# A change to a kernel

A Trainium2 kernel in Tile for eight cores. Each change is traced through the code before it is run; then its result is given, and at the end why.

## The inputs

From the reference program:

~~~python
kernel_name = 'mk_adaln_ffn_d2_seqx_r4_095542'
~~~

The reference program's inputs, by name, type and shape, before any split over the cores:

~~~text
x: bfloat16 [2, 1024, 256]
cond_1024: bfloat16 [2, 256]
L0_cond_weight: bfloat16 [256, 256]
L0_ffn_W_in: bfloat16 [256, 1024]
L0_ffn_b_in: bfloat16 [1024]
L0_ffn_W_out: bfloat16 [1024, 256]
L0_ffn_b_out: bfloat16 [256]
L1_cond_W_f: bfloat16 [256, 256]
L1_cond_b_f: bfloat16 [256]
L1_cond_W_i: bfloat16 [256, 256]
L1_cond_b_i: bfloat16 [256]
L1_cond_W_h: bfloat16 [256, 256]
L1_cond_b_h: bfloat16 [256]
L1_ffn_gate_weight: bfloat16 [8, 256]
L1_ffn_shared_gate_up: bfloat16 [1876, 256]
L1_ffn_shared_down: bfloat16 [256, 938]
L1_ffn_experts_gate_up: bfloat16 [8, 1876, 256]
L1_ffn_experts_down: bfloat16 [8, 256, 938]
~~~

## The kernel

This version passes the check below.

~~~python
import numpy as np
import concourse.bass as bass
import concourse.tile as tile
from concourse import mybir
from concourse.masks import make_identity
from concourse.kernels.custom_comms.mesh import tile_mesh_allgather_device, tile_mesh_alltoall_device
F32 = mybir.dt.float32
BF = mybir.dt.bfloat16
FP = mybir.dt.float16
I16 = mybir.dt.int16
I8 = mybir.dt.int8
U32 = mybir.dt.uint32
AL = mybir.AluOpType
AF = mybir.ActivationFunctionType
AX = mybir.AxisListType
GROUPS = [list(range(8))]
ALL8 = ("core_a", "core_b", "hbm")
XS = 64.0
FT = 118
FS = [118] * 7 + [112]
def input_shard_spec():
    return {
        "x": ("core_a", ("core_b", "hbm"), None),
        "cond_1024": ("core_a", None),
        "L0_ffn_W_in": (None, ALL8),
        "L0_ffn_W_out": (ALL8, None),
        "L1_ffn_experts_gate_up": (ALL8, None, None),
        "L1_ffn_experts_down": (ALL8, None, None),
    }
def kernel(tc, ins, outs):
    nc = tc.nc
    V, S, P, T, G = nc.vector, nc.scalar, nc.sync, nc.tensor, nc.gpsimd
    out = outs[0]
    with (
        tc.sbuf_pool(name="w", bufs=1) as w,
        tc.sbuf_pool(name="rot", bufs=3) as rot,
        tc.psum_pool(name="gb", bufs=4) as pg,
        tc.psum_pool(name="mid", bufs=2) as pmid,
        tc.psum_pool(name="tr", bufs=2) as ptr,
    ):
        def trp(dt=BF):
            return ptr.tile([128, 2048 // mybir.dt.size(dt)], dt, name="trp", tag="tr")
        def midp():
            return pmid.tile([128, 2, 256], F32, name="midp", tag="mid")
        def bank():
            return pg.tile([128, 512], F32, name="bank", tag="gb")
        def gather(dst, src, pat, stream=None):
            tile_mesh_allgather_device(tc, dst, src, pat, replica_groups=GROUPS, stream=stream)
        NS = mybir.DependencyInfo(mybir.DependencyClass.NoSync, mybir.DependencyReason.DATA)
        def after(a, b):
            tc.add_manual_dep(a.ins, b.ins.name, NS, reason="order")
        ET = mybir.EngineType
        order = tc.manual_schedule(engines={ET.PE, ET.Activation, ET.DVE})
        order.__enter__()
        h0b = w.tile([128, 2], BF, name="h0b")
        with nc.allow_non_contiguous_dma(reason="256 values"):
            P.dma_start(out=h0b[:], in_=ins["cond_1024"].rearrange("b (c p) -> p (b c)", p=128))
        w0 = w.tile([128, 2, 256], BF, name="w0")
        S.dma_start(out=w0[:], in_=ins["L0_cond_weight"].rearrange("(c p) o -> p c o", p=128))
        xn = w.tile([128, 2, 256], BF, name="xn")
        P.dma_start(out=xn[:], in_=ins["x"].rearrange("b (k p) d -> p (b k) d", p=128))
        win = w.tile([128, 2, 128], BF, name="win")
        S.dma_start(out=win[:], in_=ins["L0_ffn_W_in"].rearrange("(c p) f -> p c f", p=128))
        wout = w.tile([128, 256], BF, name="wout")
        P.dma_start(out=wout[:], in_=ins["L0_ffn_W_out"][:, :])
        idb = w.tile([128, 128], BF, name="idb")
        make_identity(nc, idb[:])
        ones = w.tile([128, 256], BF, name="ones")
        V.memset(ones[:], 1.0)
        brow = w.tile([128, 2048], BF, name="brow")
        V.memzero(brow[:])
        P.dma_start(out=brow[0:1, 0:1024], in_=ins["L0_ffn_b_in"][:].unsqueeze(0))
        for k, nm in enumerate(["L0_ffn_b_out", "L1_cond_b_f", "L1_cond_b_i", "L1_cond_b_h"]):
            P.dma_start(out=brow[0:1, 1024 + 256 * k : 1280 + 256 * k], in_=ins[nm][:].unsqueeze(0))
        egu = ins["L1_ffn_experts_gate_up"]
        edn = ins["L1_ffn_experts_down"]
        gun = w.tile([128, 2, 8, 256], BF, name="gun")
        def load_gu(h):
            P.dma_start(
                out=gun[:FT, h, 0:7, :],
                in_=egu[0, 938 * h : 938 * h + 826, :].rearrange("(j p) d -> p j d", p=FT),
            )
            P.dma_start(out=gun[:112, h, 7, :], in_=egu[0, 938 * h + 826 : 938 * h + 938, :])
        load_gu(0)
        wg3 = w.tile([128, 3, 2, 256], BF, name="wg3")
        for k, nm in enumerate(["L1_cond_W_f", "L1_cond_W_i", "L1_cond_W_h"]):
            P.dma_start(out=wg3[:, k], in_=ins[nm].rearrange("(c p) d -> p c d", p=128))
        gwn = w.tile([8, 256], BF, name="gwn")
        P.dma_start(out=gwn[:], in_=ins["L1_ffn_gate_weight"][:, :])
        pid_p = P.partition_id()
        sgu = ins["L1_ffn_shared_gate_up"]
        sdn = ins["L1_ffn_shared_down"]
        mtab = np.ones((8, 128, 2), np.float32)
        mtab[0:6, FT - 1, 0] = 0.0
        mtab[[0, 3, 4, 7], :, 1] = 0.0
        mt_d = nc.inline_tensor(mtab, name="rank_tab")
        mt = w.tile([128, 2], F32, name="mt")
        P.dma_start(out=mt[:], in_=mt_d[bass.ds(pid_p, 1), :, :].rearrange("a p c -> (a p) c"))
        off = pid_p * (FT - 1) + (pid_p // 7)
        sgn = w.tile([128, 2, 256], BF, name="sgn")
        sdnn = w.tile([128, 2, FT], BF, name="sdnn")
        dnn = w.tile([128, 2, 938], BF, name="dnn")
        def hold(*ts):
            for t in ts:
                V.memset(t, 0.0)
        def late_loads():
            hold(gun[0:1, 1, 0, 0:1], gun[0:1, 1, 7, 0:1])
            load_gu(1)
        def later_loads():
            hold(sgn[0:1, 0, 0:1], sgn[0:1, 1, 0:1], sdnn[0:1, 0, 0:1], dnn[0:1, 0, 0:1])
            for h in range(2):
                P.dma_start(out=sgn[:FT, h, :], in_=sgu[bass.ds(off + 938 * h, FT), :])
            P.dma_start(out=sdnn[:], in_=sdn[:, bass.ds(off, FT)].rearrange("(c p) i -> p c i", p=128))
            P.dma_start(out=dnn[:], in_=edn[0].rearrange("(c p) i -> p c i", p=128))
        zer = w.tile([128, 256], F32, name="zer")
        V.memset(zer[:], 0.0)
        nhalf = w.tile([128, 2], F32, name="nhalf")
        V.memset(nhalf[:], -0.5)
        m1 = w.tile([128, 4], F32, name="m1")
        V.memset(m1[:], 1e-8)
        m2 = w.tile([128, 8], F32, name="m2")
        V.memset(m2[:], 1e-8)
        thk = w.tile([128, 3, 2, 5], F32, name="thk")
        V.memset(thk[:, 0:2], 1.0)
        V.memset(thk[:, 2], 0.0)
        pid_v = V.partition_id()
        bat = V.snap(pid_v // 4)
        jj = V.snap(pid_v % 4)
        cb = V.snap((pid_v // 2) % 2)
        idf = w.tile([128, 128], F32, name="idf")
        V.tensor_copy(out=idf[:], in_=idb[:])
        idh = w.tile([128, 128], FP, name="idh")
        V.tensor_copy(out=idh[:], in_=idb[:])
        NB = 2.0**-26
        e0 = V.snap(cb * 192)
        r0 = V.snap(64 - cb * 64)
        wsS = w.tile([128, 5], F32, name="wsS")
        wsD = w.tile([128, 3], F32, name="wsD")
        ff = w.tile([128, 4], F32, name="ff")
        mn1 = w.tile([128, 2], F32, name="mn1")
        ebase = w.tile([128, 8], F32, name="ebase")
        V.memset(ebase[:], float(np.e))
        iota8 = w.tile([128, 8], F32, name="iota8")
        G.iota(iota8[:], [[1, 8]], base=0, channel_multiplier=0, allow_small_or_imprecise_dtypes=True)
        S.preload_act_table(AF.Gelu)
        def warm(n):
            pwm = trp(F32)
            for _ in range(n):
                T.matmul(pwm[:, 0:256], lhsT=ones[:, 0:128], rhs=ones[:], start=True, stop=True)
        warm(11)
        w0q = w.tile([128, 2, 256], BF, name="w0q")
        S.activation(out=w0q[:], in_=w0[:], func=AF.Square)
        h0 = w.tile([128, 2], F32, name="h0")
        V.tensor_copy(out=h0[:], in_=h0b[:])
        wy = w.tile([128, 2, 256], FP, name="wy")
        for c in range(2):
            V.tensor_scalar(out=wy[:, c], in0=w0[:, c], scalar1=h0[:, c : c + 1], scalar2=None, op0=AL.mult)
        h0q = w.tile([128, 2], BF, name="h0q")
        V.tensor_tensor(out=h0q[:], in0=h0[:], in1=h0[:], op=AL.mult)
        px = trp()
        for c in range(2):
            for k in range(2):
                T.transpose(px[:, c * 256 + k * 128 : c * 256 + (k + 1) * 128], xn[:, k, c * 128 : (c + 1) * 128], idb[:])
        xT = w.tile([128, 2, 256], BF, name="xT")
        V.tensor_copy(out=xT[:], in_=px[:, 0:512].rearrange("p (c t) -> p c t", c=2))
        pw = trp()
        for c in range(2):
            T.transpose(pw[:, c * 128 : (c + 1) * 128], win[:, c], idb[:])
        def quant_rows(src, nm):
            aw = w.tile([128, 1], F32, name=nm + "aw")
            V.tensor_reduce(out=aw[:], in_=src, axis=AX.X, op=AL.max, apply_absolute_value=True)
            V.tensor_scalar(out=aw[:], in0=aw[:], scalar1=1e-8, scalar2=None, op0=AL.max)
            rw = w.tile([128, 1], F32, name=nm + "rw")
            V.reciprocal(out=rw[:], in_=aw[:])
            V.tensor_scalar(out=rw[:], in0=rw[:], scalar1=127.0, scalar2=None, op0=AL.mult)
            return src, aw, rw
        def quant_int(src, aw, rw, nm):
            q = w.tile([128, 256], I8, name=nm + "q")
            S.activation(out=q[:], in_=src, func=AF.Copy, scale=rw[:])
            return q, aw, nm
        def dequant_w(q, aw, nm):
            ws = w.tile([128, 256], FP, name=nm + "ws")
            V.tensor_scalar(out=ws[:], in0=q[:], scalar1=aw[:], scalar2=XS / 127.0, op0=AL.mult, op1=AL.mult)
            return ws
        wi3 = quant_rows(pw[:, 0:256], "wi")
        ss = trp(F32)
        for o in range(2):
            for c in range(2):
                T.matmul(ss[:, o : o + 1], lhsT=w0q[:, c, o * 128 : (o + 1) * 128], rhs=h0q[:, c : c + 1], start=(c == 0), stop=(c == 1))
        xc = [midp()[:, 0], midp()[:, 0]]
        for o in range(2):
            for c in range(2):
                T.matmul(xc[o], lhsT=wy[:, c, o * 128 : (o + 1) * 128], rhs=xT[:, c], start=(c == 0), stop=(c == 1))
        sse = w.tile([128, 2], F32, name="sse")
        V.tensor_scalar(out=sse[:], in0=ss[:, 0:2], scalar1=256e-8, scalar2=None, op0=AL.add)
        dd = w.tile([128, 2], F32, name="dd")
        G.tensor_tensor(out=dd[:], in0=sse[:], in1=nhalf[:], op=AL.pow)
        mx = w.tile([128, 2], F32, name="mx")
        for o in range(2):
            V.tensor_reduce(out=mx[:, o : o + 1], in_=xc[o], axis=AX.X, op=AL.max, apply_absolute_value=True)
        V.tensor_tensor(out=m1[:, 0:2], in0=mx[:], in1=dd[:], op=AL.mult)
        def max_gather(m, n, nm):
            ga = w.tile([128, 8, n], F32, name=nm + "g")
            gather(ga[:], m[:], "R p f -> S p R f")
            return ga
        def max_finish(ga, nm, between=None):
            gm = w.tile([128, 1], F32, name=nm + "m")
            V.tensor_reduce(out=gm[:], in_=ga[:].rearrange("p r f -> p (r f)"), axis=AX.X, op=AL.max)
            if between:
                between()
            pb = trp(F32)
            T.transpose(pb[:, 0:128], gm[:].to_broadcast([128, 128]), idf[:])
            am = w.tile([128, 1], F32, name=nm + "a")
            V.tensor_reduce(out=am[:], in_=pb[:, 0:128], axis=AX.X, op=AL.max)
            rc = w.tile([128, 1], F32, name=nm + "r")
            V.reciprocal(out=rc[:], in_=am[:])
            return am, rc
        gax = max_gather(m1, 4, "gx")
        wiT = dequant_w(*quant_int(*wi3, "wi"))
        wT = w.tile([128, 2, 2, 1056], BF, name="wT")
        wD = w.tile([128, 9, 256], BF, name="wD")
        def fillp(alt):
            return pg.tile([128, 1024], BF, name="fillp", tag="gb") if alt else trp()
        def wt_unit(h, c, eng, alt=False):
            pt = fillp(alt)
            for j in range(8):
                T.transpose(pt[:, j * FT : j * FT + FS[j]], gun[: FS[j], h, j, c * 128 : (c + 1) * 128], idb[: FS[j], : FS[j]])
            if eng is None:
                return lambda: S.copy(out=wT[:, c, h, 0:938], in_=pt[:, 0:938])
            elif eng is S:
                S.copy(out=wT[:, c, h, 0:938], in_=pt[:, 0:938])
            else:
                V.tensor_copy(out=wT[:, c, h, 0:938], in_=pt[:, 0:938])
        def dn_unit(a, alt=False):
            pt = fillp(alt)
            n = 4 if a == 0 else 3
            for jx in range(4):
                j = 4 * a + jx
                for c in range(2):
                    T.transpose(pt[: FS[j], jx * 256 + c * 128 : jx * 256 + (c + 1) * 128], dnn[:, c, j * FT : j * FT + FS[j]], idb[:])
            S.copy(out=wD[:FT, 4 * a : 4 * a + n, :], in_=pt[:FT, 0 : n * 256].rearrange("p (j d) -> p j d", j=n))
            if a:
                S.copy(out=wD[:112, 7, :], in_=pt[:112, 768:1024])
        def sh_unit():
            pt = trp()
            for h in range(2):
                for c in range(2):
                    T.transpose(pt[:, (c * 2 + h) * 128 : (c * 2 + h) * 128 + FT], sgn[:FT, h, c * 128 : (c + 1) * 128], idb[:FT, :FT])
            S.copy(out=wT[:, :, :, 938:1056], in_=pt[:, 0:512].rearrange("p (c h f) -> p c h f", c=2, h=2)[:, :, :, 0:FT])
            pt = trp()
            for c in range(2):
                T.transpose(pt[:FT, c * 128 : (c + 1) * 128], sdnn[:, c, :], idb[:])
            S.activation(out=wD[:FT, 8, :], in_=pt[:FT, 0:256], func=AF.Copy, scale=mt[:FT, 0:1])
        def sq(acc, src):
            junk = rot.tile([128, 1056], BF, name="junk", tag="junk")
            n = int(np.prod(src.shape[1:]))
            o = junk[:, 0:n]
            if len(src.shape) == 3:
                o = o.rearrange("p (a b) -> p a b", a=src.shape[1])
            elif len(src.shape) == 4:
                o = o.rearrange("p (a b c) -> p a b c", a=src.shape[1], b=src.shape[2])
            S.activation(out=o, in_=src, func=AF.Square, accum_out=acc)
        pas = [bank() for _ in range(4)]
        def bias_in(f):
            T.matmul(pas[f // 2][:, f % 2 * 256 : f % 2 * 256 + 256], lhsT=brow[:, f * 128 : (f + 1) * 128], rhs=ones[:], start=(f % 2 == 0), stop=False, skip_group_check=True)
        wt_unit(0, 0, S)
        pw2 = trp(FP)
        for c in range(2):
            T.transpose(pw2[:, c * 128 : (c + 1) * 128], wiT[:, c * 128 : (c + 1) * 128], idh[:])
        wiq = w.tile([128, 256], FP, name="wiq")
        V.tensor_copy(out=wiq[:], in_=pw2[:, 0:256])
        wiG = w.tile([128, 8, 256], FP, name="wiG")
        gather(wiG[:], wiq[:], "R p f -> S p R f", stream="wi")
        wo3 = quant_int(*quant_rows(wout[:], "wo"), "wo")
        wgT = w.tile([128, 3, 2, 256], BF, name="wgT")
        def gate_w(k, eng):
            pt = trp()
            for c in range(2):
                for h in range(2):
                    T.transpose(pt[:, c * 256 + h * 128 : c * 256 + (h + 1) * 128], wg3[:, k, h, c * 128 : (c + 1) * 128], idb[:])
            src = pt[:, 0:512].rearrange("p (c t) -> p c t", c=2)
            if eng is S:
                S.activation(out=wgT[:, k], in_=src, func=AF.Copy, scale=XS)
            else:
                V.tensor_scalar(out=wgT[:, k], in0=src, scalar1=XS, scalar2=None, op0=AL.mult)
        for f in range(8):
            bias_in(f)
        ddq = w.tile([128, 2], F32, name="ddq")
        V.tensor_scalar(out=ddq[:], in0=dd[:], scalar1=32767.0, scalar2=None, op0=AL.mult)
        woG = w.tile([128, 8, 256], FP, name="woG")
        def send_wo():
            woq = dequant_w(*wo3)
            gather(woG[:], woq[:], "R p f -> S p R f", stream="wo")
        amx, rcx = max_finish(gax, "gx", send_wo)
        ev01 = wt_unit(0, 1, None)
        xq = w.tile([128, 2, 256], I16, name="xq")
        xs = w.tile([128, 2, 256], FP, name="xs")
        dd1 = w.tile([128, 1], F32, name="dd1")
        V.tensor_tensor(out=dd1[:], in0=ddq[:, 1:2], in1=rcx[:], op=AL.mult)
        S.activation(out=xq[:, 1], in_=xc[1], func=AF.Copy, scale=dd1[:])
        ev01()
        V.tensor_scalar(out=xq[:, 0], in0=xc[0], scalar1=ddq[:, 0:1], scalar2=rcx[:], op0=AL.mult, op1=AL.mult)
        for c in range(2):
            V.tensor_scalar(out=xs[:, c], in0=xq[:, c], scalar1=amx[:], scalar2=1.0 / (32767.0 * XS), op0=AL.mult, op1=AL.mult)
        late_loads()
        hid = w.tile([128, 8, 256], F32, name="hid")
        for k in range(4):
            for c in range(2):
                for i in range(2):
                    T.matmul(pas[k][:, i * 256 : (i + 1) * 256], lhsT=wiG[:, 2 * k + i, c * 128 : (c + 1) * 128], rhs=xs[:, c], start=False, stop=(c == 1), skip_group_check=True)
            last_gelu = S.activation(out=hid[:, 2 * k : 2 * k + 2, :], in_=pas[k][:].rearrange("p (a b) -> p a b", a=2), func=AF.Gelu)
            V.tensor_reduce(out=m2[:, k : k + 1], in_=hid[:, 2 * k : 2 * k + 2, :], axis=AX.XY, op=AL.max, apply_absolute_value=True)
        x1p = [midp()[:, 0], midp()[:, 0]]
        for c in range(2):
            T.matmul(x1p[c], lhsT=idb[:], rhs=xT[:, c], start=True, stop=False, skip_group_check=True)
            T.matmul(x1p[c], lhsT=brow[:, 1024 + c * 128 : 1024 + (c + 1) * 128], rhs=ones[:], start=False, stop=False, skip_group_check=True)
        ld = S.preload_act_table(AF.Sigmoid)
        after(ld, last_gelu)
        gah = max_gather(m2, 8, "gh")
        gwT = w.tile([128, 2, 8], F32, name="gwT")
        pt = trp()
        for c in range(2):
            T.transpose(pt[:, c * 8 : c * 8 + 8], gwn[:, c * 128 : (c + 1) * 128], idb[0:8, 0:8])
        V.tensor_copy(out=gwT[:], in_=pt[:, 0:16].rearrange("p (c e) -> p c e", c=2))
        gate_w(0, V)
        gate_w(1, V)
        gate_w(2, S)
        amh, rch = max_finish(gah, "gh", later_loads)
        tgt = [bank()[:].rearrange("p (c t) -> p c t", c=2) for _ in range(3)]
        for k in range(3):
            for h in range(2):
                T.matmul(tgt[k][:, h], lhsT=brow[:, 1280 + 256 * k + h * 128 : 1280 + 256 * k + (h + 1) * 128], rhs=ones[:], start=(h == 0), stop=False, skip_group_check=True)
        hq = w.tile([128, 8, 256], I16, name="hq")
        hs = w.tile([128, 8, 256], FP, name="hs")
        s_h = w.tile([128, 1], F32, name="s_h")
        S.activation(out=s_h[:], in_=rch[:], func=AF.Copy, scale=32767.0)
        def quant(k, eng):
            sl = slice(2 * k, 2 * k + 2)
            if eng is S:
                S.activation(out=hq[:, sl], in_=hid[:, sl], func=AF.Copy, scale=s_h[:])
            else:
                eng.tensor_scalar(out=hq[:, sl], in0=hid[:, sl], scalar1=rch[:], scalar2=32767.0, op0=AL.mult, op1=AL.mult)
        def dequant(k, eng):
            sl = slice(2 * k, 2 * k + 2)
            if True:
                eng.tensor_scalar(out=hs[:, sl], in0=hq[:, sl], scalar1=amh[:], scalar2=1.0 / (32767.0 * XS), op0=AL.mult, op1=AL.mult)
        def ffn_out(k, last):
            for f in (2 * k, 2 * k + 1):
                for c in range(2):
                    T.matmul(x1p[c], lhsT=woG[:, f, c * 128 : (c + 1) * 128], rhs=hs[:, f], start=False, stop=(last and f % 2 == 1), skip_group_check=True)
        quant(0, V)
        quant(1, S)
        dequant(0, V)
        ffn_out(0, False)
        quant(3, S)
        quant(2, V)
        dequant(1, V)
        ffn_out(1, False)
        dequant(2, V)
        ffn_out(2, False)
        dequant(3, V)
        ffn_out(3, True)
        sq(wsS[:, 0:1], wT[:, 0, 0, 0:938])
        x1h = w.tile([128, 2, 256], FP, name="x1h")
        V.tensor_scalar(out=x1h[:, 0], in0=x1p[0], scalar1=1.0 / XS, scalar2=None, op0=AL.mult)
        S.activation(out=x1h[:, 1], in_=x1p[1], func=AF.Copy, scale=1.0 / XS)
        sq(wsS[:, 1:2], wT[:, 1, 0, 0:938])
        for c in range(2):
            V.tensor_reduce(out=mn1[:, c : c + 1], in_=x1p[c], axis=AX.X, op=AL.min, apply_absolute_value=True)
        V.tensor_tensor(out=mn1[:, 0:1], in0=mn1[:, 0:1], in1=mn1[:, 1:2], op=AL.min)
        V.tensor_scalar(out=ff[:, 3:4], in0=mn1[:, 0:1], scalar1=-1.0, scalar2=None, op0=AL.mult)
        for k in range(3):
            if k == 1:
                x1g = w.tile([128, 8, 2, 256], BF, name="x1g")
                x1n = w.tile([128, 2, 256], BF, name="x1n")
                px1 = trp(FP)
                for t in range(2):
                    for c in range(2):
                        T.transpose(px1[:, t * 256 + c * 128 : t * 256 + (c + 1) * 128], x1h[:, c, t * 128 : (t + 1) * 128], idh[:])
                V.tensor_scalar(out=x1n[:], in0=px1[:, 0:512].rearrange("p (c t) -> p c t", c=2), scalar1=XS, scalar2=None, op0=AL.mult)
                gather(x1g[:], x1n[:], "R p c t -> S p R c t", stream="x1")
            for c in range(2):
                for h in range(2):
                    T.matmul(tgt[k][:, h], lhsT=wgT[:, k, c, h * 128 : (h + 1) * 128], rhs=x1h[:, c], start=False, stop=(c == 1), skip_group_check=True)
        f32t = lambda nm: w.tile([128, 2, 256], F32, name=nm)
        fg, ig, gs, f2, ic, lg, rr, aa, nn, gx, cx, Ph = [f32t(n) for n in ("fg", "ig", "gs", "f2", "ic", "lgn", "rr", "aa", "nn", "gx", "cx", "Ph")]
        Sx = w.tile([128, 2, 257], F32, name="Sx")
        G.memset(Sx[:, :, 256:257], 1.0)
        a1 = S.activation(out=fg[:], in_=tgt[0], func=AF.Sigmoid)
        a2 = S.activation(out=ig[:], in_=tgt[1], func=AF.Sigmoid)
        ld2 = S.preload_act_table_set("natural_log_exp_and_others")
        for h in range(2):
            V.scalar_tensor_tensor(out=gs[:, h], in0=fg[:, h], scalar=1e-8, in1=ig[:, h], op0=AL.add, op1=AL.add)
        for h in range(2):
            S.activation(out=lg[:, h], in_=gs[:, h], func=AF.Ln)
            last_exp = S.activation(out=rr[:, h], in_=lg[:, h], func=AF.Exp, scale=-1.0)
        for h in range(2):
            V.scalar_tensor_tensor(out=f2[:, h], in0=gs[:, h], scalar=1e-8, in1=fg[:, h], op0=AL.mult, op1=AL.add)
        V.tensor_tensor(out=ic[:], in0=tgt[2], in1=ig[:], op=AL.mult)
        QC = w.tile([128, 2, 2], F32, name="QC")
        for h in range(2):
            V.tensor_tensor(out=aa[:, h], in0=f2[:, h], in1=rr[:, h], op=AL.mult)
            G.tensor_tensor(out=nn[:, h], in0=ic[:, h], in1=rr[:, h], op=AL.mult)
            V.tensor_tensor_scan(out=Sx[:, h, 255::-1], data0=aa[:, h, ::-1], data1=zer[:], initial=1.0, op0=AL.mult, op1=AL.add)
        V.tensor_copy(out=QC[:, 0, :], in_=Sx[:, :, 0])
        for h in range(2):
            V.tensor_tensor_scan(out=gx[:, h], data0=nn[:, h], data1=aa[:, h], initial=0.0, op0=AL.add, op1=AL.mult)
        V.tensor_copy(out=QC[:, 1, :], in_=gx[:, :, 255])
        rq = w.tile([128, 8, 2, 2], F32, name="rq")
        gather(rq[:], QC[:], "R p k h -> S p R k h")
        for h in range(2):
            G.tensor_tensor(out=cx[:, h], in0=gx[:, h], in1=Sx[:, h, 1:257], op=AL.mult)
            V.tensor_tensor_scan(out=Ph[:, h], data0=aa[:, h], data1=zer[:], initial=h0[:, h : h + 1], op0=AL.mult, op1=AL.add)
        wt_unit(1, 0, S, True)
        wt_unit(1, 1, S, True)
        sh_unit()
        dn_unit(0, True)
        dn_unit(1)
        S.preload_act_table(AF.Silu)
        for c in range(2):
            sq(wsS[:, 2 + c : 3 + c], wT[:, c, 1, 0:938])
        for c in range(2):
            sq(wsD[:, c : c + 1], dnn[:, c])
        sq(wsS[:, 4:5], wT[:, :, :, 938:1056])
        sq(wsD[:, 2:3], sdnn[:])
        warm(4)
        qv = lambda k, h: rq[:, bass.ds(bat * 4, 4), k, h]
        for h in range(2):
            V.tensor_tensor_scan(out=thk[:, 0, h, 3::-1], data0=rq[:, bass.ds(bat * 4, 4), 0, h][:, ::-1], data1=zer[:, 0:4], initial=1.0, op0=AL.mult, op1=AL.add)
        tC = w.tile([128, 2, 4], F32, name="tC")
        V.tensor_tensor(out=tC[:], in0=thk[:, 0, :, 1:5], in1=rq[:, bass.ds(bat * 4, 4), 1, :].rearrange("p j h -> p h j"), op=AL.mult)
        for h in range(2):
            V.tensor_tensor_scan(out=thk[:, 1, h, 1:5], data0=qv(0, h), data1=zer[:, 0:4], initial=1.0, op0=AL.mult, op1=AL.add)
        for h in range(2):
            V.tensor_tensor_scan(out=thk[:, 2, h, 1:5], data0=tC[:, h], data1=zer[:, 0:4], initial=0.0, op0=AL.add, op1=AL.add)
        sel = w.tile([128, 3, 2], F32, name="sel")
        V.tensor_copy(out=sel[:, 0], in_=thk[:, 0, :, bass.ds(jj + 1, 1)].rearrange("p h a -> p (h a)"))
        V.tensor_copy(out=sel[:, 1:3], in_=thk[:, 1:3, :, bass.ds(jj, 1)].rearrange("p k h a -> p k (h a)"))
        tm = w.tile([128, 2, 64], F32, name="tm")
        st0 = w.tile([128, 2, 64], BF, name="st0")
        x32e = w.tile([128, 2, 2, 64], F32, name="x32e")
        for h in range(2):
            V.tensor_scalar(out=tm[:, h], in0=cx[:, h, bass.ds(e0, 64)], scalar1=sel[:, 0, h : h + 1], scalar2=sel[:, 2, h : h + 1], op0=AL.mult, op1=AL.add)
        for h in range(2):
            V.scalar_tensor_tensor(out=st0[:, h], in0=Ph[:, h, bass.ds(e0, 64)], scalar=sel[:, 1, h : h + 1], in1=tm[:, h], op0=AL.mult, op1=AL.add)
        xg0 = w.tile([128, 8, 2, 64], BF, name="xg0")
        gather(xg0[:], st0[:], "R p c t -> S p R c t", stream="x0")
        for h in range(2):
            for r in range(2):
                V.scalar_tensor_tensor(out=x32e[:, h, r], in0=Ph[:, h, bass.ds(e0, 64)], scalar=sel[:, 1, h : h + 1], in1=tm[:, h], op0=AL.mult, op1=AL.add)
        cws = [w.tile([128, 8, 1], F32, name=f"cg{q}") for q in range(3)]
        def routing(q, xq32, stream):
            pl = trp(F32)
            for c in range(2):
                T.matmul(pl[:, 0:8], lhsT=xq32(c), rhs=gwT[:, c], start=(c == 0), stop=(c == 1))
            lgt = w.tile([128, 8], F32, name=f"lgt{q}")
            V.tensor_copy(out=lgt[:], in_=pl[:, 0:8])
            mx8 = w.tile([128, 8], F32, name=f"mx8{q}")
            V.max(out=mx8[:], in_=lgt[:])
            ee = w.tile([128, 8], F32, name=f"ee{q}")
            zz = w.tile([128, 1], F32, name=f"zz{q}")
            dl = w.tile([128, 8], F32, name=f"dl{q}")
            V.tensor_scalar(out=dl[:], in0=mx8[:], scalar1=mx8[:, 0:1], scalar2=None, op0=AL.subtract)
            G.tensor_tensor(out=ee[:], in0=ebase[:], in1=dl[:], op=AL.pow)
            mi8 = w.tile([128, 8], U32, name=f"mi8{q}")
            V.max_index(out=mi8[:], in_max=mx8[:], in_values=lgt[:])
            mif = w.tile([128, 2], F32, name=f"mif{q}")
            V.tensor_copy(out=mif[:], in_=mi8[:, 0:2])
            den = w.tile([128, 1], F32, name=f"den{q}")
            def finish():
                V.tensor_reduce(out=zz[:], in_=ee[:], axis=AX.X, op=AL.add)
                V.tensor_tensor(out=den[:], in0=ee[:, 0:1], in1=ee[:, 1:2], op=AL.add)
                V.scalar_tensor_tensor(out=den[:], in0=zz[:], scalar=1e-8, in1=den[:], op0=AL.mult, op1=AL.add)
                V.reciprocal(out=den[:], in_=den[:])
            def finish2():
                wt = w.tile([128, 2], F32, name=f"wt{q}")
                V.tensor_scalar(out=wt[:], in0=ee[:, 0:2], scalar1=den[:], scalar2=None, op0=AL.mult)
                o1 = w.tile([128, 8], F32, name=f"o1{q}")
                o2 = w.tile([128, 8], F32, name=f"o2{q}")
                V.tensor_scalar(out=o1[:], in0=iota8[:], scalar1=mif[:, 0:1], scalar2=wt[:, 0:1], op0=AL.is_equal, op1=AL.mult)
                V.tensor_scalar(out=o2[:], in0=iota8[:], scalar1=mif[:, 1:2], scalar2=wt[:, 1:2], op0=AL.is_equal, op1=AL.mult)
                cw = w.tile([128, 8, 1], F32, name=f"cw{q}")
                V.tensor_tensor(out=cw[:, :, 0], in0=o1[:], in1=o2[:], op=AL.add)
                tile_mesh_alltoall_device(tc, cws[q][:], cw[:], replica_groups=GROUPS, stream=stream)
            return finish, finish2
        routing_finish = routing(2, lambda c: x32e[:, c].rearrange("p r t -> p (r t)"), "cw")
        warm(6)
        x2f = w.tile([128, 2, 256], F32, name="x2f")
        tmf = w.tile([128, 2, 256], F32, name="tmf")
        def far_x2(h):
            V.tensor_scalar(out=tmf[:, h], in0=cx[:, h], scalar1=sel[:, 0, h : h + 1], scalar2=sel[:, 2, h : h + 1], op0=AL.mult, op1=AL.add)
            V.scalar_tensor_tensor(out=x2f[:, h], in0=Ph[:, h], scalar=sel[:, 1, h : h + 1], in1=tmf[:, h], op0=AL.mult, op1=AL.add)
        mf = w.tile([128, 2], F32, name="mf")
        def far_max():
            V.tensor_reduce(out=mf[:, 0:1], in_=x2f[:, :, bass.ds(r0, 192)], axis=AX.XY, op=AL.max, apply_absolute_value=True)
            V.tensor_reduce(out=mf[:, 1:2], in_=x2f[:, :, bass.ds(e0, 64)], axis=AX.XY, op=AL.max, apply_absolute_value=True)
        def far_max2():
            V.tensor_scalar(out=ff[:, 0:1], in0=mf[:, 1:2], scalar1=mt[:, 1:2], scalar2=mf[:, 0:1], op0=AL.mult, op1=AL.max)
            V.tensor_reduce(out=ff[:, 1:2], in_=wsS[:], axis=AX.X, op=AL.add)
            V.tensor_reduce(out=ff[:, 2:3], in_=wsD[:], axis=AX.X, op=AL.add)
            gather(fgl[:], ff[:], "R p f -> S p R f", stream="fl")
        def evict_rows(o, n, rows, base):
            for k in range(n):
                for p0, p1, b, t0 in rows[k]:
                    (P if k % 2 else S).dma_start(out=out[b, t0 : t0 + p1 - p0, :], in_=o[p0:p1, k])
        def moe_compute(xr, n, cgs, hooks={}):
            N = n * 128
            accS = [ptr.tile([128, 2, 256], F32, name="accS", tag="tr") for _ in range(n // 2)]
            accE = [midp() for _ in range(n // 2)]
            shb = rot.tile([128, 4, 256], F32, name="shb", tag="shb")
            def down(f, h):
                sz = FT if f == 8 else FS[f]
                for k in range(n):
                    acc = (accS if f == 8 else accE)[k // 2]
                    T.matmul(acc[:, k % 2], lhsT=h[:sz, k * 128 : (k + 1) * 128], rhs=wD[:sz, f, :], start=(f == 8 or (f == 0 and k % 2 == 0)), stop=(f == 8 or f == 7), skip_group_check=True)
                if f == 8:
                    for a in range(n // 2):
                        S.copy(out=shb[:, 2 * a : 2 * a + 2], in_=accS[a][:])
            prev = None
            for f in [8] + list(range(8)):
                sz = FT if f == 8 else FS[f]
                f0 = f * FT if f < 8 else 938
                gu = [bank(), bank()]
                for h in range(2):
                    for c in range(2):
                        T.matmul(gu[h][:sz, :N], lhsT=wT[:, c, h, f0 : f0 + sz], rhs=xr[c], start=(c == 0), stop=(c == 1))
                sg = rot.tile([128, 512], BF, name="sg", tag="sg")
                S.activation(out=sg[:sz, :N], in_=gu[0][:sz, :N], func=AF.Silu)
                hh = rot.tile([128, 512], BF, name="hh", tag="hh")
                V.tensor_tensor(out=hh[:sz, :N], in0=gu[1][:sz, :N], in1=sg[:sz, :N], op=AL.mult)
                if f in hooks:
                    hooks[f]()
                if prev is not None:
                    down(*prev)
                prev = (f, hh)
            down(*prev)
            y = rot.tile([128, 4, 256], BF, name="y", tag="y")
            for k in range(n):
                V.scalar_tensor_tensor(out=y[:, k], in0=accE[k // 2][:, k % 2], scalar=cgs[k], in1=shb[:, k], op0=AL.mult, op1=AL.add)
            return y
        def moe_return(y, n, resid, rows, extra=None):
            m = n // 2
            zgs = []
            for q in range(2):
                ya = rot.tile([128, 8, 32 * m], BF, name="ya", tag="ya")
                tile_mesh_alltoall_device(tc, ya[:], y[:, m * q : m * q + m].rearrange("p k f -> p (k f)").rearrange("p (s f) -> p s f", s=8), replica_groups=GROUPS, stream=f"r{q}")
                z = rot.tile([128, 32 * m], BF, name="z", tag="z")
                with nc.allow_low_precision(reason="final output precision"):
                    V.tensor_reduce(out=z[:], in_=ya[:].rearrange("p r f -> p f r"), axis=AX.X, op=AL.add)
                zg = rot.tile([128, 8, 32 * m], BF, name="zg", tag="zg")
                gather(zg[:], z[:], "R p f -> S p R f", stream=f"r{q}")
                zgs.append(zg)
            if extra:
                extra()
            o = rot.tile([128, 4, 256], BF, name="o", tag="o")
            for k in range(n):
                zv = zgs[k // m][:].rearrange("p s f -> p (s f)").rearrange("p (k d) -> p k d", k=m)
                for p0, p1, ap in resid[k]:
                    V.tensor_tensor(out=o[p0:p1, k], in0=zv[p0:p1, k % m], in1=ap[p0:p1], op=AL.add)
            evict_rows(o, n, rows, None)
        cge = w.tile([128, 2], F32, name="cge")
        def near_cg():
            V.tensor_copy(out=cge[0:64, :], in_=cws[2][0:64, 0:8:4, 0])
            V.tensor_copy(out=cge[64:128, :], in_=cws[2][64:128, 3:8:4, 0])
        def near_group(hooks):
            xr = [xg0[:].rearrange("p (b j) c t -> p b j c t", b=2)[:, :, 0:4:3, c, :] for c in range(2)]
            y = moe_compute(xr, 2, [cge[:, b : b + 1] for b in range(2)], hooks)
            resid = [[(0, 64, x1g[:, 4 * b, 0, :]), (64, 128, x1g[:, 4 * b + 3, 1, :])] for b in range(2)]
            rows = [[(0, 64, b, 0), (64, 128, b, 960)] for b in range(2)]
            return y, 2, resid, rows
        def full_group(q, j0, hooks={}):
            xv = [xab[q][:].rearrange("p (b j) c t -> p b j c t", b=2)[:, :, :, c] for c in range(2)]
            xr = [xv[c][:, :, j0 : 4 - j0 : 3 - 2 * j0, :] for c in range(2)]
            tiles = [(b, j) for b in range(2) for j in (j0, 3 - j0)]
            half = [(j // 2) if q == 0 else 1 - j // 2 for b, j in tiles]
            y = moe_compute(xr, 4, [cws[q][:, b * 4 + j, :] for b, j in tiles], hooks)
            resid = [[(0, 128, x1g[:, b * 4 + j, hf, :])] for (b, j), hf in zip(tiles, half)]
            rows = [[(0, 128, b, j * 256 + hf * 128)] for (b, j), hf in zip(tiles, half)]
            return y, 4, resid, rows
        x1f = x1g[:].rearrange("p r k d -> p (r k) d")
        def early_rows(b):
            S.dma_start(out=out[b, 128:896, :].rearrange("(k p) d -> p k d", p=128), in_=x1f[:, 8 * b + 1 : 8 * b + 7])
            S.dma_start(out=out[b, 64:128, :], in_=x1f[64:128, 8 * b])
            S.dma_start(out=out[b, 896:960, :], in_=x1f[0:64, 8 * b + 7])
        fgl = w.tile([128, 8, 4], F32, name="fgl")
        regs = []
        fr = w.tile([1, 4], F32, name="fr")
        def flag_read():
            fg2 = w.tile([128, 4], F32, name="fg2")
            V.tensor_reduce(out=fg2[:], in_=fgl[:].rearrange("p r f -> p f r"), axis=AX.X, op=AL.max)
            pf = trp(F32)
            for k in range(4):
                T.transpose(pf[0:1, k * 128 : (k + 1) * 128], fg2[:, k : k + 1], idf[:])
            V.tensor_reduce(out=fr[:], in_=pf[0:1, 0:512].rearrange("p (k t) -> p k t", k=4), axis=AX.X, op=AL.max)
        def flag_reg():
            fi = w.tile([1, 1], mybir.dt.int32, name="fi")
            fx = w.tile([1, 4], F32, name="fx")
            V.tensor_scalar(out=fx[:, 0:1], in0=fr[:, 0:1], scalar1=2.0**40, scalar2=None, op0=AL.mult)
            V.tensor_tensor(out=fx[:, 0:1], in0=fx[:, 0:1], in1=fx[:, 0:1], op=AL.mult)
            V.scalar_tensor_tensor(out=fx[:, 1:2], in0=fr[:, 2:3], scalar=1.0, in1=fr[:, 1:2], op0=AL.add, op1=AL.mult)
            V.tensor_tensor(out=fx[:, 1:2], in0=fx[:, 1:2], in1=fx[:, 0:1], op=AL.mult)
            V.scalar_tensor_tensor(out=fi[:], in0=fx[:, 1:2], scalar=-(2.0**-36), in1=fr[:, 3:4], op0=AL.mult, op1=AL.is_gt)
            return nc.values_load(fi[0:1, 0:1], min_val=0, max_val=1)
        far_x2(0)
        far_x2(1)
        hooks = {
            8: lambda: (far_max(), early_rows(0)),
            0: far_max2,
            1: lambda: (routing_finish[0](), early_rows(1)),
            2: routing_finish[1],
            7: lambda: (near_cg(), flag_read()),
        }
        g0 = near_group(hooks)
        moe_return(*g0, extra=lambda: regs.append(flag_reg()))
        order.__exit__(None, None, None)
        with tc.If(regs[0] < 1):
            xab, x32 = [], []
            for q in range(2):
                o0 = cb * 128 if q == 0 else 128 - cb * 128
                x32.append(w.tile([128, 2, 128], F32, name=f"s3{q}"))
                V.tensor_copy(out=x32[q][:], in_=x2f[:, :, bass.ds(o0, 128)])
                st1 = w.tile([128, 2, 128], BF, name=f"st1{q}")
                V.tensor_copy(out=st1[:], in_=x32[q][:])
                xab.append(w.tile([128, 8, 2, 128], BF, name=f"xg1{q}"))
                gather(xab[q][:], st1[:], "R p c t -> S p R c t")
                for part in routing(q, lambda c: x32[q][:, c], None):
                    part()
            for q in range(2):
                for j0 in range(2):
                    moe_return(*full_group(q, j0))
~~~

## The check

Each version is built for the chip and then run in the instruction-level simulator with its race detector on. The run must end, and the outputs must be finite and agree with the reference within bounds. A version can fail by a data race, a semaphore race, a deadlock, NaN or inf, wrong values, a read of memory that it has not written, or a refusal by the build. The simulator fills memory that was never written with NaN and refuses most reads of bytes that still belong to an earlier tile. Tile gives a tile its slot at its first write; tiles of one tag take their slots in the order in which the code first writes them, while other ready work may be reordered; a deadlock over slots is found when the kernel is built. The race detector takes semaphore waits and drains, with what follows from them, as order. Queue order serves between TensorE's matmuls and transposes, except in the row-tile case below; on another engine it does not order a compute instruction's write after an earlier compute instruction's read, whatever the distance. It also counts as data races, when nothing orders them, two engines on one PSUM bank and 32-partition quadrant, reads included; two matmuls from different row tiles of one tiling mode into one bank and quadrant; and two Pool instructions in which different Q7 cores both read or both write the same 16 partitions, the cores being counted from each operand's start partition. A wait on an engine's compute instruction covers its earlier compute instructions. Most reads of SBUF or PSUM bytes last written under another tensor's name are refused, padding included.

## Change 1, to the kernel above

~~~diff
--- before.py
+++ after.py
@@ -124,6 +124,7 @@
         V.memset(thk[:, 0:2], 1.0)
         V.memset(thk[:, 2], 0.0)
         pid_v = V.partition_id()
+        pid_g = G.partition_id()
         bat = V.snap(pid_v // 4)
         jj = V.snap(pid_v % 4)
         cb = V.snap((pid_v // 2) % 2)
@@ -132,10 +133,11 @@
         idh = w.tile([128, 128], FP, name="idh")
         V.tensor_copy(out=idh[:], in_=idb[:])
         NB = 2.0**-26
+        gcb = G.snap((pid_g // 2) % 2)
         e0 = V.snap(cb * 192)
         r0 = V.snap(64 - cb * 64)
         wsS = w.tile([128, 5], F32, name="wsS")
-        wsD = w.tile([128, 3], F32, name="wsD")
+        wsD = w.tile([128, 4], F32, name="wsD")
         ff = w.tile([128, 4], F32, name="ff")
         mn1 = w.tile([128, 2], F32, name="mn1")
         ebase = w.tile([128, 8], F32, name="ebase")
@@ -419,11 +421,8 @@
         S.preload_act_table(AF.Silu)
         for c in range(2):
             sq(wsS[:, 2 + c : 3 + c], wT[:, c, 1, 0:938])
-        for c in range(2):
-            sq(wsD[:, c : c + 1], dnn[:, c])
-        sq(wsS[:, 4:5], wT[:, :, :, 938:1056])
-        sq(wsD[:, 2:3], sdnn[:])
-        warm(4)
+        sq(wsD[:, 0:1], dnn[:, 0])
+        warm(17)
         qv = lambda k, h: rq[:, bass.ds(bat * 4, 4), k, h]
         for h in range(2):
             V.tensor_tensor_scan(out=thk[:, 0, h, 3::-1], data0=rq[:, bass.ds(bat * 4, 4), 0, h][:, ::-1], data1=zer[:, 0:4], initial=1.0, op0=AL.mult, op1=AL.add)
@@ -438,7 +437,7 @@
         V.tensor_copy(out=sel[:, 1:3], in_=thk[:, 1:3, :, bass.ds(jj, 1)].rearrange("p k h a -> p k (h a)"))
         tm = w.tile([128, 2, 64], F32, name="tm")
         st0 = w.tile([128, 2, 64], BF, name="st0")
-        x32e = w.tile([128, 2, 2, 64], F32, name="x32e")
+        x32e = w.tile([128, 2, 64], F32, name="x32e")
         for h in range(2):
             V.tensor_scalar(out=tm[:, h], in0=cx[:, h, bass.ds(e0, 64)], scalar1=sel[:, 0, h : h + 1], scalar2=sel[:, 2, h : h + 1], op0=AL.mult, op1=AL.add)
         for h in range(2):
@@ -446,8 +445,13 @@
         xg0 = w.tile([128, 8, 2, 64], BF, name="xg0")
         gather(xg0[:], st0[:], "R p c t -> S p R c t", stream="x0")
         for h in range(2):
-            for r in range(2):
-                V.scalar_tensor_tensor(out=x32e[:, h, r], in0=Ph[:, h, bass.ds(e0, 64)], scalar=sel[:, 1, h : h + 1], in1=tm[:, h], op0=AL.mult, op1=AL.add)
+            V.scalar_tensor_tensor(out=x32e[:, h], in0=Ph[:, h, bass.ds(e0, 64)], scalar=sel[:, 1, h : h + 1], in1=tm[:, h], op0=AL.mult, op1=AL.add)
+        x2f = w.tile([128, 2, 256], F32, name="x2f")
+        tmf = w.tile([128, 2, 256], F32, name="tmf")
+        for h in range(2):
+            G.tensor_scalar(out=tmf[:, h], in0=cx[:, h], scalar1=sel[:, 0, h : h + 1], scalar2=sel[:, 2, h : h + 1], op0=AL.mult, op1=AL.add)
+        def far_x2(h):
+            V.scalar_tensor_tensor(out=x2f[:, h], in0=Ph[:, h], scalar=sel[:, 1, h : h + 1], in1=tmf[:, h], op0=AL.mult, op1=AL.add)
         cws = [w.tile([128, 8, 1], F32, name=f"cg{q}") for q in range(3)]
         def routing(q, xq32, stream):
             pl = trp(F32)
@@ -483,13 +487,8 @@
                 V.tensor_tensor(out=cw[:, :, 0], in0=o1[:], in1=o2[:], op=AL.add)
                 tile_mesh_alltoall_device(tc, cws[q][:], cw[:], replica_groups=GROUPS, stream=stream)
             return finish, finish2
-        routing_finish = routing(2, lambda c: x32e[:, c].rearrange("p r t -> p (r t)"), "cw")
-        warm(6)
-        x2f = w.tile([128, 2, 256], F32, name="x2f")
-        tmf = w.tile([128, 2, 256], F32, name="tmf")
-        def far_x2(h):
-            V.tensor_scalar(out=tmf[:, h], in0=cx[:, h], scalar1=sel[:, 0, h : h + 1], scalar2=sel[:, 2, h : h + 1], op0=AL.mult, op1=AL.add)
-            V.scalar_tensor_tensor(out=x2f[:, h], in0=Ph[:, h], scalar=sel[:, 1, h : h + 1], in1=tmf[:, h], op0=AL.mult, op1=AL.add)
+        routing_finish = routing(2, lambda c: x32e[:, c].unsqueeze(1).to_broadcast([128, 2, 64]), "cw")
+        warm(8)
         mf = w.tile([128, 2], F32, name="mf")
         def far_max():
             V.tensor_reduce(out=mf[:, 0:1], in_=x2f[:, :, bass.ds(r0, 192)], axis=AX.XY, op=AL.max, apply_absolute_value=True)
@@ -506,13 +505,14 @@
         def moe_compute(xr, n, cgs, hooks={}):
             N = n * 128
             accS = [ptr.tile([128, 2, 256], F32, name="accS", tag="tr") for _ in range(n // 2)]
-            accE = [midp() for _ in range(n // 2)]
+            accE = [midp() for _ in range(2)]
+            m = n // 2
             shb = rot.tile([128, 4, 256], F32, name="shb", tag="shb")
             def down(f, h):
                 sz = FT if f == 8 else FS[f]
                 for k in range(n):
-                    acc = (accS if f == 8 else accE)[k // 2]
-                    T.matmul(acc[:, k % 2], lhsT=h[:sz, k * 128 : (k + 1) * 128], rhs=wD[:sz, f, :], start=(f == 8 or (f == 0 and k % 2 == 0)), stop=(f == 8 or f == 7), skip_group_check=True)
+                    acc = accS[k // 2][:, k % 2] if f == 8 else accE[k // m][:, k % m]
+                    T.matmul(acc, lhsT=h[:sz, k * 128 : (k + 1) * 128], rhs=wD[:sz, f, :], start=(f == 8 or (f == 0 and k % m == 0)), stop=(f == 8 or f == 7), skip_group_check=True)
                 if f == 8:
                     for a in range(n // 2):
                         S.copy(out=shb[:, 2 * a : 2 * a + 2], in_=accS[a][:])
@@ -536,7 +536,7 @@
             down(*prev)
             y = rot.tile([128, 4, 256], BF, name="y", tag="y")
             for k in range(n):
-                V.scalar_tensor_tensor(out=y[:, k], in0=accE[k // 2][:, k % 2], scalar=cgs[k], in1=shb[:, k], op0=AL.mult, op1=AL.add)
+                V.scalar_tensor_tensor(out=y[:, k], in0=accE[k // m][:, k % m], scalar=cgs[k], in1=shb[:, k], op0=AL.mult, op1=AL.add)
             return y
         def moe_return(y, n, resid, rows, extra=None):
             m = n // 2
@@ -559,15 +559,30 @@
                     V.tensor_tensor(out=o[p0:p1, k], in0=zv[p0:p1, k % m], in1=ap[p0:p1], op=AL.add)
             evict_rows(o, n, rows, None)
         cge = w.tile([128, 2], F32, name="cge")
+        x1e = w.tile([128, 2, 256], BF, name="x1e")
+        yas = [w.tile([128, 9, 32], BF, name=f"ya{q}") for q in range(2)]
+        def near_return(y):
+            zgs = []
+            for q in range(2):
+                tile_mesh_alltoall_device(tc, yas[q][:, 0:8], y[:, q].rearrange("p (s f) -> p s f", s=8), replica_groups=GROUPS, stream=f"r{q}")
+                z = w.tile([128, 32], BF, name=f"z{q}")
+                with nc.allow_low_precision(reason="final output precision"):
+                    V.tensor_reduce(out=z[:], in_=yas[q][:].rearrange("p r f -> p f r"), axis=AX.X, op=AL.add)
+                zg = w.tile([128, 8, 32], BF, name=f"zg{q}")
+                gather(zg[:], z[:], "R p f -> S p R f", stream=f"r{q}")
+                zgs.append(zg)
+            flag_read()
+            regs.append(flag_reg())
+            for q in range(2):
+                o = zgs[q][:].rearrange("p s f -> p (s f)")
+                (P if q else S).dma_start(out=out[q].rearrange("(a t) d -> a t d", t=64)[0:16:15], in_=o)
         def near_cg():
             V.tensor_copy(out=cge[0:64, :], in_=cws[2][0:64, 0:8:4, 0])
             V.tensor_copy(out=cge[64:128, :], in_=cws[2][64:128, 3:8:4, 0])
         def near_group(hooks):
             xr = [xg0[:].rearrange("p (b j) c t -> p b j c t", b=2)[:, :, 0:4:3, c, :] for c in range(2)]
             y = moe_compute(xr, 2, [cge[:, b : b + 1] for b in range(2)], hooks)
-            resid = [[(0, 64, x1g[:, 4 * b, 0, :]), (64, 128, x1g[:, 4 * b + 3, 1, :])] for b in range(2)]
-            rows = [[(0, 64, b, 0), (64, 128, b, 960)] for b in range(2)]
-            return y, 2, resid, rows
+            return y
         def full_group(q, j0, hooks={}):
             xv = [xab[q][:].rearrange("p (b j) c t -> p b j c t", b=2)[:, :, :, c] for c in range(2)]
             xr = [xv[c][:, :, j0 : 4 - j0 : 3 - 2 * j0, :] for c in range(2)]
@@ -589,9 +604,11 @@
             fg2 = w.tile([128, 4], F32, name="fg2")
             V.tensor_reduce(out=fg2[:], in_=fgl[:].rearrange("p r f -> p f r"), axis=AX.X, op=AL.max)
             pf = trp(F32)
-            for k in range(4):
-                T.transpose(pf[0:1, k * 128 : (k + 1) * 128], fg2[:, k : k + 1], idf[:])
-            V.tensor_reduce(out=fr[:], in_=pf[0:1, 0:512].rearrange("p (k t) -> p k t", k=4), axis=AX.X, op=AL.max)
+            T.transpose(pf[0:4, 0:128], fg2[:], idf[:])
+            fr4 = w.tile([4, 1], F32, name="fr4")
+            V.tensor_reduce(out=fr4[:], in_=pf[0:4, 0:128], axis=AX.X, op=AL.max)
+            T.transpose(pf[0:1, 256:260], fr4[:], idf[0:4, 0:4])
+            V.tensor_copy(out=fr[:], in_=pf[0:1, 256:260])
         def flag_reg():
             fi = w.tile([1, 1], mybir.dt.int32, name="fi")
             fx = w.tile([1, 4], F32, name="fx")
@@ -601,17 +618,24 @@
             V.tensor_tensor(out=fx[:, 1:2], in0=fx[:, 1:2], in1=fx[:, 0:1], op=AL.mult)
             V.scalar_tensor_tensor(out=fi[:], in0=fx[:, 1:2], scalar=-(2.0**-36), in1=fr[:, 3:4], op0=AL.mult, op1=AL.is_gt)
             return nc.values_load(fi[0:1, 0:1], min_val=0, max_val=1)
-        far_x2(0)
-        far_x2(1)
+        def resid_near():
+            G.tensor_copy(out=x1e[0:64], in_=x1g[0:64, 0:8:4, 0, :])
+            G.tensor_copy(out=x1e[64:128], in_=x1g[64:128, 3:8:4, 1, :])
+            for q in range(2):
+                G.tensor_copy(out=yas[q][:, 8], in_=x1e[:, q, bass.ds(pid_g * 32, 32)])
         hooks = {
-            8: lambda: (far_max(), early_rows(0)),
-            0: far_max2,
-            1: lambda: (routing_finish[0](), early_rows(1)),
-            2: routing_finish[1],
-            7: lambda: (near_cg(), flag_read()),
+            8: lambda: (sq(wsD[:, 1:2], dnn[:, 1, 0:469]), resid_near()),
+            0: lambda: (sq(wsD[:, 2:3], dnn[:, 1, 469:938]), routing_finish[0]()),
+            1: lambda: (sq(wsS[:, 4:5], wT[:, :, :, 938:1056]), routing_finish[1](), early_rows(0)),
+            2: lambda: (sq(wsD[:, 3:4], sdnn[:]), early_rows(1)),
+            3: lambda: far_x2(0),
+            4: lambda: far_x2(1),
+            5: far_max,
+            6: far_max2,
+            7: near_cg,
         }
         g0 = near_group(hooks)
-        moe_return(*g0, extra=lambda: regs.append(flag_reg()))
+        near_return(g0)
         order.__exit__(None, None, None)
         with tc.If(regs[0] < 1):
             xab, x32 = [], []
~~~

### Trace

**Step 1, the hunks in order.**
- `pid_g`, `gcb`: Pool registers. `gcb` has no reader.
- `wsD` grows from `[128, 3]` to `[128, 4]`. Of the `wsD` squares only `sq(wsD[:, 0:1], dnn[:, 0])` stays early, and `warm(4)` becomes `warm(17)`.
- `x32e` becomes `[128, 2, 64]`, written once per `h`.
- `x2f` and `tmf` move up. `tmf` is now written by two `G.tensor_scalar`.
- `routing` takes a broadcast `lhsT`; `warm(6)` becomes `warm(8)`.
- `moe_compute`: `accE` always has two `mid` tiles, indexed `k // m`, `k % m`.
- `x1e`, `yas` and `near_return` are new. The residual is slot 8 of a nine-way reduce, and output goes straight from `zgs`.
- `flag_read`: one `[128, 4]` transpose, then a `[4, 1]` transpose, in one `tr` bank.
- `resid_near`: four Pool copies, two of them on half the partitions. Hooks are redistributed over f = 8, 0..7.

**Step 2, accumulator columns.** Is every column of `wsD` and `wsS` written before `far_max2` reads it? `wsD` column 0 is written before the group, column 1 in hook 8, column 2 in hook 0 and column 3 in hook 2. `wsS[:, 4:5]` is written in hook 1. The loop order is `[8] + list(range(8))`, and `far_max2` is hook 6. The halves 0:469 and 469:938 cover `dnn[:, 1]`; 469 × 2 = 938 bytes is a legal bf16 start. Each `sq` fits in `junk` (at most 472 elements here). Covered.

**Step 3, the far state.** `tmf` is written by Pool before `far_x2(0)` (hook 3) and `far_x2(1)` (hook 4) read it. `far_max` in hook 5 then reads a complete `x2f`. The Pool operands `cx`, `sel` and `tmf` are all SBUF, so no PSUM rule applies. The If block also reads `x2f`, later.

**Step 4, the routing operand.** `x32e[:, c].unsqueeze(1).to_broadcast([128, 2, 64])` is 128 stationary columns with a zero step on the middle dimension. The old code stored those two copies explicitly, so the logits are the same. The partition comes from dim 0, and the later dims are element steps.

**Step 5, `accE` for n = 2 and n = 4.** At n = 2, m = 1: k = 0 goes to `accE[0][:, 0]` and k = 1 to `accE[1][:, 0]`, each with `start` at f = 0 in its own bank. Trips f = 1..6 add, and f = 7 stops. At n = 4, m = 2 the indices are the old ones, with `start` at k = 0 and k = 2. The two `mid` slots follow the two `x1p` tiles, whose last readers precede. Banks remain 4 + 2 + 2 = 8.

**Step 6, `tr` order.** `accS` is first written in `down(8)` during trip f = 0. Hook 8 and hook 0 take no `tr` tile. `pf` now comes after the group, when `shb` has been copied. No slot cycle appears.

**Step 7, `flag_read`.** `pf[0:4, 0:128]` is the transpose of `fg2`. The reduce gives `fr4[4, 1]`. The second transpose writes `pf[0:1, 256:260]` in the same bank, but its input `fr4` comes from the reduce that read the first result, so the VectorE read and the TensorE write are ordered through `fr4`. The copy to `fr` follows. Column meaning is kept: 0..3 of `ff`.

**Step 8, the residual's values.** Partitions 0–63 of `x1e[:, b]` take ranks 0 and 4 with k = 0, which is tokens 0–63. Partitions 64–127 take ranks 3 and 7 with k = 1, which is tokens 960–1023. Core s adds columns 32s..32s+31, the slice that the all-to-all gives it, so the residual enters once. `zg` holds 8 × 32 = 256 columns. `[0:16:15]` selects a = 0 and a = 15, i.e. rows 0–63 and 960–1023, disjoint from `early_rows` (64–959). The DMA pairs a `[2, 64, 256]` view with a `[128, 256]` source. The element counts agree at 32768; whether unequal shapes are accepted cannot be seen from the printed lines.

**Step 9, who writes `yas`.** Slots 0:8 come from the all-to-all and slot 8 from `G.tensor_copy(out=yas[q][:, 8], ...)`; the reduce reads all nine after both. The new SBUF tiles take about 3.3 KiB, a small growth.

**Step 10, Pool neighbours.** The passing code's visible Pool compute instructions all start at partition 0. The new `G.tensor_copy(out=x1e[64:128], in_=x1g[64:128, 3:8:4, 1, :])` starts at 64. With cores counted from the operand's start, cores 0–3 read and write partitions 64–127. A full-width Pool instruction serves those partitions with cores 4–7. The Trainium skill's GPSIMD page says consecutive Pool instructions are no barrier: a core starts the next instruction as soon as its own share is done.

Does a wait separate this copy from its full-width neighbours? The following `yas` copies read `x1e`, so they carry a read-after-write dependency on it, for which a wait is due. That side closes.

**Step 11, the preceding side.** Earlier in code order on Pool stand `G.tensor_tensor(out=ee[:], in0=ebase[:], in1=dl[:], op=AL.pow)` and the two `tmf` instructions, all over 128 partitions. The half copy's operands are `x1g`, filled by the "x1" gather much earlier, and the fresh `x1e`. Neither is touched by `ee` or `tmf`, so no data dependency asks for a wait on them. `ee` is awaited by VectorE in `routing_finish[0]`, but the copy does not wait on VectorE.

Could the wait for `x1g` cover `ee`? The gather left before the scans that feed `ee`, so its arrival says nothing about `ee`. Pool is also not in `manual_schedule(engines={ET.PE, ET.Activation, ET.DVE})`, so the copies may move up. Their neighbours are then `nn`, `cx` or `tmf`, also full width and sharing no bytes with them.

Unless a wait separates them, core 0 can finish its share of `ee` and of the first half copy, then begin on partitions 64–79 while core 4 is still on partitions 64–79 for `ee`. Two different cores then read, and write, the same 16 partitions with no data dependency ordering them. The check counts that as a data race when nothing else orders them, whichever bytes are involved.

**Step 12, the first half copy.** `x1e[0:64]` starts at 0, so cores 0–3 own partitions 0–63 as in full-width work. No clash there.

**Step 13, weighing.** Arithmetic, slots, PSUM banks and accumulator columns trace through. The likely fault is the Pool copy starting at partition 64, beside full-width Pool work with no shared data. The unequal DMA shapes are a lesser, unseen risk at the build. An ordering wait inside the unprinted collective helpers could still hide the clash. The forecast is a data race between Pool instructions.

Verdict before the run: it fails with a data race (chance of passing: 30 in 100).

### Result

The version was refused by the build.

~~~text
AssertionError: matmul: the stationary operand (lhsT) lowers to [[128, 128], [0, 2], [1, 64]], which must be a [K, M] pattern with exactly one free dimension (got 3 dims including the partition dim); slice or rearrange lhsT so its free dims merge (the compiler back end: "RHS AP can only have one free dimension")
~~~

## Trying a fix

The message shows a stationary operand `[[128, 128], [0, 2], [1, 64]]`: 128 partitions, then a dimension of step 0 and count 2, then 64 contiguous elements. That is `x32e[:, c].unsqueeze(1).to_broadcast([128, 2, 64])`, passed by change 1 to `routing(2, ...)` and used there as `lhsT=xq32(c)`. Steps 0 and 1 cannot merge into one free dimension, so step 4 of the trace compared only values. The old `x32e` held both copies, and `p (r t)` merged into one run of 128. `pl` needs 128 output rows, so a repair must store both copies. Restoring the shape, the inner loop and the merged view does that without column tiles. The broadcast of `gm` in `max_finish` has one free dimension, and the If block passes `x32[q][:, c]`, a plain run.

~~~diff
--- before.py
+++ after.py
@@ -438,5 +438,5 @@
         tm = w.tile([128, 2, 64], F32, name="tm")
         st0 = w.tile([128, 2, 64], BF, name="st0")
-        x32e = w.tile([128, 2, 64], F32, name="x32e")
+        x32e = w.tile([128, 2, 2, 64], F32, name="x32e")
         for h in range(2):
             V.tensor_scalar(out=tm[:, h], in0=cx[:, h, bass.ds(e0, 64)], scalar1=sel[:, 0, h : h + 1], scalar2=sel[:, 2, h : h + 1], op0=AL.mult, op1=AL.add)
@@ -446,5 +446,6 @@
         gather(xg0[:], st0[:], "R p c t -> S p R c t", stream="x0")
         for h in range(2):
-            V.scalar_tensor_tensor(out=x32e[:, h], in0=Ph[:, h, bass.ds(e0, 64)], scalar=sel[:, 1, h : h + 1], in1=tm[:, h], op0=AL.mult, op1=AL.add)
+            for r in range(2):
+                V.scalar_tensor_tensor(out=x32e[:, h, r], in0=Ph[:, h, bass.ds(e0, 64)], scalar=sel[:, 1, h : h + 1], in1=tm[:, h], op0=AL.mult, op1=AL.add)
         x2f = w.tile([128, 2, 256], F32, name="x2f")
         tmf = w.tile([128, 2, 256], F32, name="tmf")
@@ -488,5 +489,5 @@
                 tile_mesh_alltoall_device(tc, cws[q][:], cw[:], replica_groups=GROUPS, stream=stream)
             return finish, finish2
-        routing_finish = routing(2, lambda c: x32e[:, c].unsqueeze(1).to_broadcast([128, 2, 64]), "cw")
+        routing_finish = routing(2, lambda c: x32e[:, c].rearrange("p r t -> p (r t)"), "cw")
         warm(8)
         mf = w.tile([128, 2], F32, name="mf")
~~~

Each `x32e[:, c]` now holds 2 × 64 contiguous elements, which lower to one free dimension of 128, as in the passing kernel. The tile grows by 512 bytes per partition, and all 128 rows of `pl` are written. The refusal may have hidden two faults: the unequal shapes in the final DMA, and the Pool copy into `x1e[64:128]` beside full-width Pool work, step 11. The second weighs heavily, so a race is the likelier outcome. Chance of passing: 30 in 100.

The patched version was refused by the build.

~~~text
(TensorScalarPtr: I-612)Source Kernel "test_kernel:timed_kernel"File "kernel.py",line 428 [INTERNAL_ERROR] [NCC_IBIR243] Access pattern out of bounds. Pattern: [[32,128],[-4,4]] - Please open a support ticket at https:/issues/new. You may also be able to obtain more information using the 'XLA_IR_DEBUG' and 'XLA_HLO_DEBUG' environment variables.
~~~

### A second try, on top of the first

The first fault is gone: `lhsT` is accepted, and another refusal shows. Line 428 is the first scan into `thk[:, 0, h, 3::-1]`. Its `data0`, `rq[:, bass.ds(bat * 4, 4), 0, h][:, ::-1]`, is the pattern in the message: `rq` has 8 × 2 × 2 = 32 elements per partition, and four ranks backwards give step -4, count 4. The start is held in a register; counted from offset 0 the run reaches -12. The line also stands in the passing kernel, so that the new Pool registers or the changed placement exposed it is only likely. A repair must give the reversed read a printed start: a forward copy into a small tile, reversed there like `aa[:, h, ::-1]`. The other register-held slices step forwards. Step 11's Pool copy from partition 64 still stands, so VectorE takes it.

~~~diff
--- before.py
+++ after.py
@@ -425,6 +425,8 @@
         warm(17)
         qv = lambda k, h: rq[:, bass.ds(bat * 4, 4), k, h]
-        for h in range(2):
-            V.tensor_tensor_scan(out=thk[:, 0, h, 3::-1], data0=rq[:, bass.ds(bat * 4, 4), 0, h][:, ::-1], data1=zer[:, 0:4], initial=1.0, op0=AL.mult, op1=AL.add)
+        qr = w.tile([128, 4, 2], F32, name="qr")
+        V.tensor_copy(out=qr[:], in_=rq[:, bass.ds(bat * 4, 4), 0, :])
+        for h in range(2):
+            V.tensor_tensor_scan(out=thk[:, 0, h, 3::-1], data0=qr[:, ::-1, h], data1=zer[:, 0:4], initial=1.0, op0=AL.mult, op1=AL.add)
         tC = w.tile([128, 2, 4], F32, name="tC")
         V.tensor_tensor(out=tC[:], in0=thk[:, 0, :, 1:5], in1=rq[:, bass.ds(bat * 4, 4), 1, :].rearrange("p j h -> p h j"), op=AL.mult)
@@ -622,5 +624,5 @@
         def resid_near():
             G.tensor_copy(out=x1e[0:64], in_=x1g[0:64, 0:8:4, 0, :])
-            G.tensor_copy(out=x1e[64:128], in_=x1g[64:128, 3:8:4, 1, :])
+            V.tensor_copy(out=x1e[64:128], in_=x1g[64:128, 3:8:4, 1, :])
             for q in range(2):
                 G.tensor_copy(out=yas[q][:, 8], in_=x1e[:, q, bass.ds(pid_g * 32, 32)])
~~~

The reversed scan now starts at element 6 + h of the 8 in `qr` and steps by -2 down to h, inside the tile. `qr` adds 32 bytes per partition. With the upper copy on VectorE, every remaining printed Pool compute instruction starts at partition 0, and the `yas` copies wait for both halves through `x1e`. A second back-end refusal, or a race inside an unprinted collective helper around `yas`, is the remaining risk. Chance of passing: 60 in 100.

The patched version passed the check.

The run confirms the two hunks of the last try together, on top of the three of the first; neither of the two was tested alone, and the patched version was not run on a chip. It ends both refusals, takes back the saving of one `x32e` write per `h`, adds one small copy and moves one Pool copy to VectorE. "must give the reversed read a printed start" goes too far: the passing kernel has that line. In the first try, "must store both copies" leaves out two 64-column matmuls, and step 4 compared more than "only values". The blame on Pool registers or placement was a guess.

## Why change 1 failed

The builder's rule decides the first refusal: a stationary operand has one free dimension. Two dims of more than one element, the inner one contiguous, merge only where the outer step equals the length of the inner run, here 64, and a repeat has step 0. Before the change, the stored copies had steps 64 and 1, so `rearrange` made them one run of 128.

The second rule is the back end's: it refuses an access pattern that it finds out of bounds of its tensor. A backward read stays inside only if its start is counted in. The slice of `rq` begins at `bat * 16 + 12 + h` elements and ends at `bat * 16 + h`, which is inside the 32 for `bat` 0 or 1, so the code's own arithmetic is sound. What protected the same line in the passing kernel is not shown. The forward copy into `qr` leaves the register start on a forward read, and the reversal has a fixed start. The scan gets the same four values as before, so this part of the patch only quiets the back end's check; it mends no wrong read.

On a chip. The build refuses this version, so no program exists and nothing reaches a chip.

The trace in hindsight. Step 4 went wrong. It visited the exact line and closed it with "The partition comes from dim 0, and the later dims are element steps", a rule about partitions that says nothing of how many free dims a stationary operand may have. Equal logits were taken as legality. Writing the view out as steps and counts, and checking them against that limit, would have shown two free dims that do not merge.

Steps 10 to 13 forecast a race between `G.tensor_copy(out=x1e[64:128], ...)` and full-width Pool work. Neither refused version was simulated, and the patched version has that copy on VectorE, so the runs neither bear the forecast out nor refute it. The hazard itself is real on trn2.

Step 8's doubt over the output DMA's unequal shapes is answered: the line stands in the patched version and was accepted. Step 2's "at most 472 elements" holds only for the `sq` calls in the hooks, where `wT[:, :, :, 938:1056]` gives 2 × 2 × 118 = 472; the early `sq` of `dnn[:, 0]` takes 938, and both fit the 1056 of `junk`.

To carry over. When a change gives a matmul's `lhsT` a new view, write the view out as [step, count] pairs and check that its free dims merge into one; a zero-step repeat over a run of more than one element does not.
